# A change to a kernel

A Trainium2 kernel in raw Bass. Each change is traced through the code before it is run; then its result is given, and at the end why.

## The inputs

From the reference program:

~~~python
kernel_name = 'mk_xattn_ffn_d1_seqx_r4_ae4b90'
~~~

The reference program's inputs, by name, type and shape:

~~~text
x: float32 [4, 512, 512]
ctx_512: float32 [4, 512, 128]
L0_xattn_W0: float32 [8, 128, 64]
L0_xattn_a_self0: float32 [8, 64]
L0_xattn_a_neigh0: float32 [8, 64]
L0_xattn_b0: float32 [8, 64]
L0_xattn_W1: float32 [8, 512, 64]
L0_xattn_a_self1: float32 [8, 64]
L0_xattn_a_neigh1: float32 [8, 64]
L0_xattn_b1: float32 [8, 64]
L0_ffn_W1: float32 [2048, 512]
L0_ffn_W2: float32 [512, 2048]
~~~

## The kernel

This version passes the check below. Parts that the changes do not touch are left out, as marked.

~~~python
import concourse.bass as bass
from concourse import mybir
from contextlib import ExitStack
FP32 = mybir.dt.float32
FP16 = mybir.dt.float16
BF16 = mybir.dt.bfloat16
ALU = mybir.AluOpType
ACT = mybir.ActivationFunctionType
AX = mybir.AxisListType
P = 128
G, N, F_IN = 4, 512, 128
H, F_OUT = 8, 64
D = H * F_OUT
FF = 2048
RT = N // P
NT = G * RT
KD = D // P
# ... lines 18 to 22 left out
EPS = 1e-5
# ... lines 24 to 32 left out
    def add(self, ins):
        self.n += 1
        ins.then_inc(self.sem, 1)
def general_attention(nc, A, x2, ident, sb, pb, sem):
# ... lines 37 to 69 left out
    const_in, x_in, t_out, t_in = sem("g_const_in"), sem("g_x_in"), sem("g_t_out"), sem("g_t_in")
# ... lines 71 to 80 left out
    with nc.Block() as block:
        @block.sync
        def _(sp):
            sp.dma_start(W[0][:, 0, :], A["w0"]).then_inc(const_in, 16)
            sp.dma_start(W[1][:], A["w1"].rearrange("(c p) d -> p c d", p=P)).then_inc(const_in, 16)
            for l in range(2):
                for k in range(2):
                    sp.dma_start(a_bc[:, l, k, :], A["a"][l][k].partition_broadcast(P)).then_inc(const_in, 16)
                sp.dma_start(b_bc[:, l, :], A["b"][l].partition_broadcast(P)).then_inc(const_in, 16)
            with sp.Fori(0, G) as g:
                sp.wait_ge(x2_ready, 1 + g)
                sp.dma_start(xg[:], x_v[bass.ds(g, 1)].rearrange("o p t d -> (o p) t d")).then_inc(x_in, 16)
                sp.dma_start(ctxT[:, 0, :], A["ctxT"][bass.ds(g, 1)].rearrange("o f n -> (o f) n")).then_inc(x_in, 16)
# ... lines 94 to 99 left out
        def _(pool):
            nc.gpsimd.memset(half[:], -0.5).then_inc(half_set, 1)
            pool.wait_ge(half_set, 1)
            with pool.Fori(0, G) as g:
                pool.wait_ge(var_ready, g + 1)
                nc.gpsimd.tensor_tensor(rstd[:], tmp[:], half[:], ALU.pow).then_inc(rstd_ready, 1)
        @block.tensor
        def _(pe):
            pe.sem_inc(pT_mm, 1)
            pe.sem_inc(o_mm, 1)
            pe.wait_ge(v_ready, 1)
            with pe.Fori(0, G) as g:
                pe.wait_ge(x_in, 32 * g + 32)
# ... lines 113 to 167 left out
        def _(act):
            act.sem_inc(p_ready, 1)
            act.sem_inc(pT_ready, 1)
            with act.Fori(0, G) as g:
                for l in range(2):
# ... lines 173 to 180 left out
                    with act.Fori(0, H) as h:
                        for t in range(RT):
# ... lines 183 to 191 left out
                            nc.scalar.activation(prob[:, k, :], e_s[:, k, :], ACT.Exp, bias=nmx[:, k, 1:2],
                                                 accum_out=rsum[:, k, 0:1]).then_inc(p_ready, 1)
# ... lines 194 to 199 left out
        def _(dve):
            dve.sem_inc(o_ready, 1)
            dve.sem_inc(x2_ready, 1)
# ... lines 203 to 210 left out
            dve.sem_inc(v_ready, 1)
# ... lines 212 to 215 left out
            with dve.Fori(0, G) as g:
                link = Chain(dve, chain, before + g * per_all)
                dve.wait_ge(x_in, 32 * g + 32)
# ... lines 219 to 226 left out
                dve.sem_inc(var_ready, 1)
# ... lines 228 to 233 left out
                for l in range(2):
# ... lines 235 to 237 left out
                    dve.sem_inc(st_ready, 1)
                    outer = link.base + link.n
                    with dve.Fori(0, H) as h:
                        dve.wait_ge(t_in, 32 * g + 16 * (l + 1))
                        hl = Chain(dve, chain, outer + h * per_h)
                        for t in range(RT):
# ... lines 244 to 255 left out
                            dve.sem_inc(e_ready, 1)
# ... lines 257 to 259 left out
                            nc.vector.scalar_tensor_tensor(
                                out=o[:, t, bass.ds(h * F_OUT, F_OUT)], in0=psO[k][:], scalar=rsum[:, k, 1:2],
                                in1=b_bc[:, l, bass.ds(h * F_OUT, F_OUT)], op0=ALU.mult, op1=ALU.add).then_inc(o_ready, 1)
# ... lines 263 to 269 left out
                    if l == 0:
                        dve.sem_inc(h_ready, 1)
# ... lines 272 to 274 left out
def feed_forward(nc, A, x2, wq, wdeq, ident16, sb, pb, sem):
# ... lines 276 to 306 left out
    with nc.Block() as block:
        @block.gpsimd
        def _(pool):
            nc.gpsimd.memset(nhalf[:], -0.5).then_inc(half_set, 1)
            pool.wait_ge(half_set, 1)
            with pool.Fori(0, G) as g:
                pool.wait_ge(xvar, g + 1)
                nc.gpsimd.tensor_tensor(xrs[:], xve[:], nhalf[:], ALU.pow).then_inc(xrstd, 1)
        @block.sync
        def _(sp):
# ... lines 317 to 320 left out
            for j in range(2):
                sp.wait_ge(stored[j], 16 * (NT // 2))
        @block.tensor
        def _(pe):
            def transpose_x(g2, i2, n, first=False):
                pe.wait_ge(xq, g2 + 1)
                if not first:
                    pe.wait_ge(xqT_ready, n)
                for c in range(KD):
                    last = nc.tensor.transpose(ps_x[:, c * P:(c + 1) * P], q16_t(g2, i2)[:, c * P:(c + 1) * P], ident16[:])
                last.then_inc(xT, 1)
# ... lines 332 to 388 left out
        def _(act):
            def copy_xT(n, j, first=False):
                act.wait_ge(xT, n + 1)
                if not first:
                    act.wait_ge(f1, FC * (n - 1))
                nc.scalar.activation(xqT[:, j].rearrange("p c n -> p (c n)"), ps_x[:], ACT.Copy,
                                     bias=-ROUND16).then_inc(xqT_ready, 1)
            def silus(n, i, g, j, first=False):
                if i == 0:
                    act.wait_ge(xdq_ready, g + 1)
                if not first:
                    act.wait_ge(hq, n - 1)
                for c in range(FC):
                    act.wait_ge(f1, FC * n + c + 1)
                    nc.scalar.activation(hid[:, j, c * D:(c + 1) * D], ps_1[c % 2][:], ACT.Silu,
                                         scale=xdq[:, i:i + 1]).then_inc(silu, 1)
# ... lines 405 to 431 left out
        def _(dve):
            def dequant_x():
                nc.vector.tensor_scalar(xdq[:], xan[:], wdeq[:, 0:1], None, ALU.mult).then_inc(xdq_ready, 1)
            PER_X, PER_T = RT * 4 + 1 + 4, 4
            def prepare_x(g, link):
# ... lines 437 to 453 left out
                nc.vector.tensor_scalar(xve[:], xmv[:, :, 1], EPS, None, ALU.add).then_inc(xvar, 1)
# ... lines 455 to 466 left out
            def round_h(n, j, link, first=False):
# ... lines 468 to 474 left out
                nc.vector.tensor_scalar(h16[:, j, :], hid[:, j, :], ham[:, j, 2:3], ROUND16,
                                        ALU.mult, ALU.add).then_inc(hq, 1)
# ... lines 477 to 482 left out
            def result(n, j, first=False):
# ... lines 484 to 487 left out
                nc.vector.scalar_tensor_tensor(out=res[:, j, :], in0=ps_2[:], scalar=ham[:, j, 3:4], in1=xv,
                                               op0=ALU.mult, op1=ALU.add).then_inc(outr, 1)
# ... lines 490 to 521 left out
def wait(eng, sem, value):
    if not isinstance(value, int) or value > 0:
        eng.wait_ge(sem, value)
# ... lines 525 to 528 left out
def one_neighbour(nc, A, wq, wdeq, ident, ident16, verdict, sb, pb, sem):
    NS = 6
    PC = FF
    X = sb("x_all", [P, NT, D], FP32)
    raw = sb("w_raw", [P, NS, PC], FP32)
# ... lines 534 to 538 left out
    ones = sb("ones", [P, P], FP32)
    w0 = sb("w0", [P, D], FP32)
    w1 = sb("w1", [P, KD, D], FP32)
    b0T = sb("b0T", [P, KD], FP32)
# ... lines 543 to 554 left out
    junk = sb("squares", [P, D], FP32)
    sumsq = sb("x_sumsq", [P, NT], FP32)
# ... lines 557 to 567 left out
    phalf = sb("half", [P, 64], FP32)
    rest = sb("wait_carrier", [P, 1], FP32)
    q16 = sb("x_rounded", [P, 2, 2, D], FP16)
    xqT = sb("xqT", [P, 2, KD, P], BF16)
    hid = sb("hidden", [P, 2, FF], FP32)
    hmx = sb("h_chunk_max", [P, FC], FP32)
    ham = sb("h_absmax", [P, 2, 4], FP32)
    h16 = sb("h_rounded", [P, 2, FF], FP16)
    b1r = hid[0:96, 0, 0:2 * D].rearrange("p (k d) -> p k d", k=2)
# ... lines 577 to 593 stand in the diff
    ps_2 = pb("ps_2", [P, D], FP32)
    ps_g = [pb(f"ps_g{i}", [P, D], FP32) for i in range(2)]
    idx_dram = nc.dram_tensor("idx_scratch", [NT * P, 1], mybir.dt.uint32)
    idx_v = idx_dram.ap().rearrange("(g p t) o -> p g (t o)", g=G, t=RT)
    ctx_rows = A["ctx"].rearrange("g n f -> (g n) f")
    x_v = A["x"].rearrange("g (p t) d -> p g (t d)", t=RT)
    out_v = A["out"].rearrange("g (p t) d -> p g (t d)", t=RT)
    ff_v = [A["ff1"].rearrange("(c p) f -> p c f", p=P), A["ff2"].rearrange("(c p) d -> p c d", p=P)]
    names = ("id_set ones_set sel_set half_set chain summed wtotal scaled rounded clipped wq_done idx_ready "
             "b1_ready yT_mm yT_cp h0_mm e0 h0_done g1_mm e1 g1_done sq_done x2_done xvar xrstd xq xdq_ready "
             "xT xqT_ready f1 silu hq hTt hqT_a hqT_b f2 outr asq_done norm_sq norm_ready n_mm pow_in pow_out "
             "c_ready warmed c_mm v_in v_mm verdict_ready pow2_in pow2_out").split()
    S = {n: sem("s_" + n) for n in names}
    (id_set, ones_set, sel_set, half_set, chain, summed, wtotal, scaled, rounded, clipped, wq_done, idx_ready,
     b1_ready, yT_mm, yT_cp, h0_mm, e0, h0_done, g1_mm, e1, g1_done, sq_done, x2_done, xvar, xrstd, xq, xdq_ready,
     xT, xqT_ready, f1, silu, hq, hTt, hqT_a, hqT_b, f2, outr, asq_done, norm_sq, norm_ready, n_mm, pow_in, pow_out,
     c_ready, warmed, c_mm, v_in, v_mm, verdict_ready, pow2_in, pow2_out) = (S[n] for n in names)
    x_in = [sem(f"s_x_in{g}") for g in range(G)]
    ff_in = [[sem(f"s_ff_in{i}_{c}") for c in range(KD)] for i in range(2)]
    w0_in, w1_in, b_in, ctx_in, row_in = (sem(f"s_{n}") for n in ("w0_in", "w1_in", "b_in", "ctx_in", "row_in"))
    idx_out, cg_in = [sem("s_idx_out0"), sem("s_idx_out")], sem("s_cg_in")
    idx2_in = [sem(f"s_idx2_in{t}") for t in range(RT)]
    stored = [sem(f"s_stored{i}") for i in range(2)]
    def store_places(eng, g):
        eng.dma_start(idx_v[:, g, :], idx[:, g * RT:(g + 1) * RT, :].rearrange("p t o -> p (t o)")).then_inc(idx_out[min(g, 1)], 16)
# ... lines 619 to 622 left out
    with nc.Block() as block:
        @block.sync
        def _(sp):
            def load_x(g):
                sp.dma_start(X[:, g * RT:(g + 1) * RT, :].rearrange("p t d -> p (t d)"), x_v[:, g, :]).then_inc(x_in[g], 16)
            def load_piece(i, c):
                dst, src = raw[:, slot[i][c], :], ff_v[i]
                n = KD if i == 0 else KF
                src = src[:, c * n // KD:(c + 1) * n // KD, :].rearrange("p c f -> p (c f)") if i == 0 else \
                    src[:, c * n // KD:(c + 1) * n // KD, :]
                if i:
                    dst = dst.rearrange("p (c f) -> p c f", f=D)
                sp.dma_start(dst, src).then_inc(ff_in[i][c], 16)
            load_x(0)
            sp.dma_start(w0[:], A["w0"]).then_inc(w0_in, 16)
            sp.dma_start(b0T[:], A["b0T"]).then_inc(b_in, 16)
            sp.dma_start(b1[:], A["b"][1].partition_broadcast(96)).then_inc(b_in, 16)
# ... lines 640 to 670 stand in the diff
                    sp.wait_ge(outr, RT * g + t + 1)
                    sp.dma_start(out_v[:, bass.ds(g, 1), t * D:(t + 1) * D], res[:, j:j + 1, :]).then_inc(stored[j], 16)
            for j in range(2):
                sp.wait_ge(stored[j], 16 * (NT // 2))
        @block.gpsimd
        def _(pool):
            for n, i in enumerate((ident, ident16)):
# ... lines 678 to 683 left out
            nc.gpsimd.memset(phalf[:], 0.5).then_inc(half_set, 1)
            pool.wait_ge(half_set, 1)
            def second_places(g):
                if g:
                    pool.wait_ge(idx_ready, RT * (g + 1))
                    store_places(pool, g)
                    pool.wait_ge(idx_out[1], 16 * g)
                else:
                    pool.wait_ge(idx_out[0], 16)
                for t in range(RT):
                    n = RT * g + t
                    nc.gpsimd.indirect_dma_start(
                        out=idx2[:, n, :], out_offset=None, in_=idx_dram.ap(),
                        in_offset=bass.IndirectOffsetOnAxis(ap=idx[:, n, :], axis=0)).then_inc(idx2_in[t], 16)
            def gather(g):
                wait(pool, yT_mm, g)
                for t in range(RT):
                    pool.wait_ge(idx2_in[t], 16 * (g + 1))
                    nc.gpsimd.indirect_dma_start(
                        out=cg[:, t, :], out_offset=None, in_=ctx_rows,
                        in_offset=bass.IndirectOffsetOnAxis(ap=idx2[:, RT * g + t, :], axis=0)).then_inc(cg_in, 16)
            def add_x(n, j):
                pool.wait_ge(g1_done, n + 1)
                x = at(X, n)
                nc.gpsimd.tensor_tensor(x, x, gb[:, j, :], ALU.add).then_inc(x2_done, 1)
            def root(m):
                pool.wait_ge(xvar, m + 1)
                nc.gpsimd.tensor_tensor(xrs[:], xve[:], nhalf[:], ALU.pow).then_inc(xrstd, 1)
            second_places(0)
            gather(0)
            second_places(1)
            gather(1)
            for g in range(G):
                for t in range(RT):
                    if g and t == 2:
                        root(2 * g)
                    add_x(RT * g + t, t % 2)
                    if g == 0 and t == 2:
                        root(0)
                root(2 * g + 1)
# ... lines 724 to 733 stand in the diff
                pe.wait_ge(summed, 2 * i + 2)
                nc.tensor.matmul(ps_2[:, i:i + 1], ones[:], wsum[:, i:i + 1], start=True, stop=True).then_inc(wtotal, 1)
            def gat_transpose(g):
                wait(pe, g1_done, RT * g)
                pe.wait_ge(cg_in, 16 * RT * (g + 1))
                for t in range(RT):
                    last = nc.tensor.transpose(first_banks(g)[0][:, t * P:(t + 1) * P], cg[:, t, :], ident[:])
                last.then_inc(yT_mm, 1)
            def gat_first(g, pieces=range(KD)):
                for c in pieces:
                    if c == 0:
                        pe.wait_ge(yT_cp, g + 1)
                    if c >= 2 and not (isinstance(g, int) and g == 0):
                        pe.wait_ge(h0_done, KD * g + c - 1)
                    nc.tensor.matmul(first_banks(g)[1][c][:], w0[:, c * P:(c + 1) * P], yT[:],
                                     start=True, stop=True).then_inc(h0_mm, 1)
            def gat_second(g, tiles):
                for t in tiles:
                    if t == 0:
                        pe.wait_ge(h0_done, KD * (g + 1))
                    if t >= 2:
                        pe.wait_ge(g1_done, RT * g + t - 1)
                    ps = ps_g[(t + 1) % 2]
                    nc.tensor.matmul(ps[:], sel[:], b1p[:], start=True, stop=False)
                    for c in range(KD):
                        last = nc.tensor.matmul(ps[:], hT[:, c, t * P:(t + 1) * P], w1[:, c, :],
                                                start=False, stop=(c == KD - 1))
                    last.then_inc(g1_mm, 1)
            def transpose_x(n, i):
                if i % 2 == 0:
                    pe.wait_ge(xq, n // 2 + 1 if isinstance(n, int) else (n - i) // 2 + i // 2 + 1)
                wait(pe, xqT_ready, n)
                for c in range(KD):
                    last = nc.tensor.transpose(ps_x[:, c * P:(c + 1) * P],
                                               q16[:, i // 2, i % 2, c * P:(c + 1) * P], ident16[:])
                last.then_inc(xT, 1)
            w1q = wq[0][:].rearrange("p (c f) -> p c f", c=KD)
            w2q = wq[1][:].rearrange("p (c d) -> p c d", c=KF)
            def hidden(n, j):
# ... lines 773 to 775 left out
                for c in range(FC):
                    wait(pe, silu, FC * n + c - 1)
# ... lines 778 to 781 left out
            def transpose_h(n, j):
                pe.wait_ge(hq, n + 1)
                for b, copied in enumerate((hqT_a, hqT_b)):
                    wait(pe, copied, n)
# ... lines 786 to 790 left out
            def project(n, j, part):
                if part == 0:
                    wait(pe, outr, n)
# ... lines 794 to 799 left out
            def body(g, gat=True, final=False):
                for i in range(RT):
                    n = RT * g + i
                    transpose_h(n, i % 2)
                    if not (final and i == RT - 1):
                        hidden(n + 1, (i + 1) % 2)
                    if gat and i == 0:
                        gat_transpose(g + 1)
# ... lines 808 to 829 stand in the diff
            def slack_row():
                pe.wait_ge(v_in, 1)
# ... lines 832 to 840 stand in the diff
            pe.wait_ge(b1_ready, 1)
            gat_second(0, range(RT))
            weight_total(1)
            transpose_x(0, 0)
            transpose_x(1, 1)
# ... lines 846 to 848 left out
            body(0)
            with pe.Fori(1, G - 1) as g:
                body(g)
            body(G - 1, gat=False, final=True)
        @block.scalar
        def _(act):
            def sum_piece(i, c):
                act.wait_ge(ff_in[i][c], 16)
                wait(act, asq_done, KD * i + c)
                nc.scalar.activation(hid[:, 1, :], raw[:, slot[i][c], :], ACT.Abs,
                                     accum_out=wsums[:, i, c:c + 1]).then_inc(asq_done, 1)
            def round_piece(i, c):
                n = KD * i + c
                wait(act, wq_done, n - 1)
                nc.scalar.activation(w16[:, c % 2, :], raw[:, slot[i][c], :], ACT.Copy, scale=wscale[:, i:i + 1],
                                     bias=ROUND16).then_inc(rounded, 1)
            def copy_yT(g):
# ... lines 866 to 873 stand in the diff
                    nc.scalar.activation(E[:, (c + 1) % 2, :], first_banks(g)[1][c][:], ACT.Exp,
                                         bias=b0T[:, c:c + 1]).then_inc(e0, 1)
            def warm_silu():
                nc.scalar.activation(warm[0:1, 1:2], warm[0:1, 0:1], ACT.Silu).then_inc(warmed, 1)
            def gat_second(g, tiles):
                for t in tiles:
                    act.wait_ge(g1_mm, RT * g + t + 1)
                    nc.scalar.activation(E[:, (t + 1) % 2, :], ps_g[(t + 1) % 2][:], ACT.Exp).then_inc(e1, 1)
            def squares(g, tiles=range(RT)):
                act.wait_ge(x_in[g], 16)
                for t in tiles:
                    n = RT * g + t
                    wait(act, sq_done, n)
                    nc.scalar.activation(junk[:], X[:, n, :], ACT.Square,
                                         accum_out=sumsq[:, n:n + 1]).then_inc(sq_done, 1)
            def copy_xT(n, j):
                act.wait_ge(xT, n + 1)
                wait(act, f1, FC * (n - 1))
                nc.scalar.activation(xqT[:, j].rearrange("p c n -> p (c n)"), ps_x[:], ACT.Copy,
                                     bias=-ROUND16).then_inc(xqT_ready, 1)
            def silus(n, i):
                if i % 2 == 0:
                    act.wait_ge(xdq_ready, (n - i) // 2 + i // 2 + 1)
                wait(act, hq, n - 1)
                for c in range(FC):
                    act.wait_ge(f1, FC * n + c + 1)
                    nc.scalar.activation(hid[:, i % 2, c * D:(c + 1) * D], ps_1[c % 2][:], ACT.Silu,
                                         scale=xdq[:, i // 2, i % 2:i % 2 + 1]).then_inc(silu, 1)
            def copy_hT(n, j):
                act.wait_ge(hTt, 2 * n + 1)
                wait(act, f2, n - 1)
                nc.scalar.activation(hqT[:, j, 0:HK].rearrange("p c n -> p (c n)"), ps_h[0][:], ACT.Copy,
                                     bias=-ROUND16).then_inc(hqT_a, 1)
            def body(g, gat=True, final=False, between=()):
                for i in range(RT):
                    n = RT * g + i
# ... lines 910 to 937 stand in the diff
            act.wait_ge(idx_ready, RT)
# ... lines 939 to 974 stand in the diff
                link(nc.vector.max(top[:, n, :], X[:, n, :]))
                link(nc.vector.max_index(place[:, n % 2, :], top[:, n, :], X[:, n, :]))
                nc.vector.tensor_scalar(idx[:, n, :], place[:, n % 2, 0:1], float(N - 1), float(n // RT * N),
                                        ALU.min, ALU.add).then_inc(idx_ready, 1)
            def split_b1():
                dve.wait_ge(b_in, 32)
# ... lines 981 to 991 left out
            def weight_scale(i):
                dve.wait_ge(asq_done, KD * (i + 1))
                nc.vector.tensor_reduce(wsum[:, i:i + 1], wsums[:, i, :], AX.X, ALU.add).then_inc(summed, 2)
# ... lines 995 to 998 left out
            def clip_piece(i, c):
                dve.wait_ge(rounded, KD * i + c + 1)
                link(nc.vector.tensor_scalar(w16[:, c % 2, :], w16[:, c % 2, :], ROUND16 - 1, ROUND16 + 1,
                                             ALU.max, ALU.min))
                nc.vector.tensor_scalar(wq[i][:, c * PC:(c + 1) * PC], w16[:, c % 2, :], -ROUND16, None,
                                        ALU.add).then_inc(wq_done, 1)
            def gat_first(g):
                for c in range(KD):
                    k = (c + 1) % 2
                    ps = first_banks(g)[1][c]
                    dve.wait_ge(e0, KD * g + c + 1)
                    link(nc.vector.tensor_scalar(E[:, k, :], E[:, k, :], 1.0, -1.0, ALU.min, ALU.add))
                    nc.vector.scalar_tensor_tensor(out=hT[:, c, :], in0=ps[:], scalar=b0T[:, c:c + 1],
                                                   in1=E[:, k, :], op0=ALU.add, op1=ALU.max).then_inc(h0_done, 1)
            def gat_second(g, tiles):
                for t in tiles:
                    n = RT * g + t
                    k = (t + 1) % 2
                    dve.wait_ge(e1, n + 1)
                    link(nc.vector.tensor_scalar(E[:, k, :], E[:, k, :], 1.0, -1.0, ALU.min, ALU.add))
                    wait(dve, x2_done, n - 1)
                    nc.vector.tensor_tensor(gb[:, t % 2, :], ps_g[k][:], E[:, k, :], ALU.max).then_inc(g1_done, 1)
            def statistics(g, q):
# ... lines 1022 to 1029 left out
                nc.vector.tensor_scalar(xve[:], xmv[:, :, 1], EPS, None, ALU.add).then_inc(xvar, 1)
# ... lines 1031 to 1035 left out
            def round_x(g, q):
                dve.wait_ge(xrstd, 2 * g + q + 1)
                link(nc.vector.tensor_tensor(xan[:], xam[:], xrs[:], ALU.mult))
                link(nc.vector.tensor_scalar(xan[:], xan[:], QMIN_SCALE, 1.0 / QMAX, ALU.max, ALU.mult))
                link(nc.vector.reciprocal(xiv[:], xan[:]))
                link(nc.vector.tensor_tensor(xA[:], xiv[:], xrs[:], ALU.mult))
                wait(dve, silu, FC * (RT * (g - 1) + 2 * q + 2))
                nc.vector.tensor_scalar(xdq[:, q, :], xan[:], wdeq[:, 0:1], None, ALU.mult).then_inc(xdq_ready, 1)
                for t in range(2):
                    last = nc.vector.tensor_scalar(q16[:, q, t, :], xc[:, t, :], xA[:, t:t + 1], ROUND16,
                                                   ALU.mult, ALU.add)
                last.then_inc(xq, 1)
            def round_h(n, j):
# ... lines 1049 to 1056 left out
                wait(dve, hTt, 2 * (n - 1))
                nc.vector.tensor_scalar(h16[:, j, :], hid[:, j, :], ham[:, j, 2:3], ROUND16,
                                        ALU.mult, ALU.add).then_inc(hq, 1)
            def copy_hT(n, j):
                dve.wait_ge(hTt, 2 * n + 2)
                wait(dve, f2, n - 1)
                nc.vector.tensor_scalar(hqT[:, j, HK:KF].rearrange("p c n -> p (c n)"), ps_h[1][:], -ROUND16, None,
                                        ALU.add).then_inc(hqT_b, 1)
            def result(n, j):
                link(nc.vector.tensor_scalar(ham[:, j, 3:4], ham[:, j, 1:2], wdeq[:, 1:2], None, ALU.mult))
                dve.wait_ge(f2, n + 1)
                wait(dve, stored[j], 8 * (n - j))
                nc.vector.scalar_tensor_tensor(out=res[:, j, :], in0=ps_2[:], scalar=ham[:, j, 3:4], in1=at(X, n),
                                               op0=ALU.mult, op1=ALU.add).then_inc(outr, 1)
            def body(g, gat=True, final=False, between=()):
                for i in range(RT):
                    n = RT * g + i
                    if not (isinstance(n, int) and n == 0):
                        result(n - 1, (i - 1) % 2)
                    copy_hT(n, i % 2)
                    if not (final and i == RT - 1):
                        round_h(n + 1, (i + 1) % 2)
                    if gat and i == 0:
# ... lines 1080 to 1116 stand in the diff
                link(nc.vector.tensor_tensor(small[:, 5:6], small[:, 3:4], small[:, 1:2], ALU.mult))
                link(nc.vector.tensor_tensor(small[:, 6:7], small[:, 4:5], small[:, 5:6], ALU.add))
                nc.vector.tensor_scalar(small[:, 8:9], small[:, 6:7], 2.1 / -MASK_VAL, 256.0 / -MASK_VAL,
                                        ALU.mult, ALU.add).then_inc(c_ready, 1)
            def row_slack():
                dve.wait_ge(c_mm, 1)
                dve.wait_ge(pow2_out, 1)
                link(nc.vector.tensor_scalar(bnd[:], ps_g[0][:, 16:17], 2.0 ** -18, None, ALU.add))
                link(nc.vector.tensor_scalar(far[:, 0, :], top[:, :, 0], -1.0, None, ALU.mult))
                link(nc.vector.tensor_tensor(far[:, 0, :], far[:, 0, :], top[:, :, 0], ALU.max))
                link(nc.vector.tensor_scalar(far[:, 0, :], far[:, 0, :], 2.0 ** -19, None, ALU.mult))
                link(nc.vector.scalar_tensor_tensor(out=far[:, 0, :], in0=rms[:], scalar=bnd[:], in1=far[:, 0, :],
                                                    op0=ALU.mult, op1=ALU.add))
                link(nc.vector.tensor_tensor(far[:, 1, :], top[:, :, 0], top[:, :, 1], ALU.subtract))
                link(nc.vector.tensor_tensor(far[:, 1, :], far[:, 1, :], far[:, 0, :], ALU.subtract))
                nc.vector.tensor_reduce(slack[:], far[:, 1, :], AX.X, ALU.min).then_inc(v_in, 1)
            link = Chain(dve, chain)
            link.add(nc.vector.memset(ones[:], 1.0))
            dve.wait_ge(chain, link.n)
            dve.sem_inc(ones_set, 1)
            dve.wait_ge(x_in[0], 16)
            for t in range(RT):
# ... lines 1139 to 1168 stand in the diff
                link = Chain(dve, chain, base + (g - 1) * per_g)
# ... lines 1170 to 1179 stand in the diff
            result(NT - 1, (NT - 1) % 2)
            dve.wait_ge(verdict_ready, 1)
def attention_and_feed_forward(nc, A):
    with ExitStack() as ctx:
        def scope(c):
            return (lambda n, s, d: c.enter_context(nc.sbuf_tensor(n, s, d)),
                    lambda n, s, d: c.enter_context(nc.psum_tensor(n, s, d)),
                    lambda n: c.enter_context(nc.semaphore(n)))
        sb, pb, sem = scope(ctx)
        ident = sb("ident", [P, P], FP32)
# ... lines 1190 to 1196 left out
        with nc.If(proved == 0):
# ... lines 1198 to 1200 left out
            with ExitStack() as c:
                feed_forward(nc, A, x2, wq, wdeq, ident16, *scope(c))
def kernel(**inputs):
    import numpy as np
    import concourse.bacc as bacc
    from concourse.bass_utils import run_bass_kernel_spmd
    i = {k: np.asarray(v) for k, v in inputs.items()}
    arrays = {
        "x": i["x"],
        "ctx": i["ctx_512"],
        "ctxT": i["ctx_512"].transpose(0, 2, 1),
        "w0": i["L0_xattn_W0"].transpose(1, 0, 2).reshape(F_IN, D),
        "w1": i["L0_xattn_W1"].transpose(1, 0, 2).reshape(D, D),
# ... lines 1214 to 1222 stand in the diff
    nc = bacc.Bacc("TRN2", target_bir_lowering=False, num_devices=1)
    ap = {k: nc.dram_tensor(f"in_{k}", v.shape, mybir.dt.from_np(v.dtype), kind="ExternalInput").ap()
          for k, v in arrays.items()}
    out = nc.dram_tensor("out_0", (G, N, D), FP32, kind="ExternalOutput").ap()
    A = dict(ap, out=out, a=[[ap["as0"], ap["an0"]], [ap["as1"], ap["an1"]]], b=[ap["b0"], ap["b1"]])
    attention_and_feed_forward(nc, A)
    r = run_bass_kernel_spmd(nc, [{f"in_{k}": v for k, v in arrays.items()}], core_ids=[0])
    return r.results[0]["out_0"]
~~~

## The check

Each version is built for the chip and then run in the instruction-level simulator with its race detector on. The run must end, and the outputs must be finite and agree with the reference within bounds. A version can fail by a data race, a semaphore race, a deadlock, NaN or inf, wrong values, a read of memory that it has not written, or a refusal by the build. The simulator fills memory that was never written with NaN and refuses most reads of bytes that still belong to an earlier tile. The race detector takes semaphore waits and drains, with what follows from them, as order. Queue order serves between TensorE's matmuls and transposes, except in the row-tile case below; on another engine it does not order a compute instruction's write after an earlier compute instruction's read, whatever the distance. It also counts as data races, when nothing orders them, two engines on one PSUM bank and 32-partition quadrant, reads included; two matmuls from different row tiles of one tiling mode into one bank and quadrant; and two Pool instructions in which different Q7 cores both read or both write the same 16 partitions, the cores being counted from each operand's start partition. A wait on an engine's compute instruction covers its earlier compute instructions. Most reads of SBUF or PSUM bytes last written under another tensor's name are refused, padding included.

## Change 1, to the kernel above

~~~diff
--- before.py
+++ after.py
@@ -577,17 +577,21 @@
     b1h = h16[0:96, 0, 0:2 * D].bitcast(BF16).rearrange("p (k d) -> p k d", k=2)
     hqT = sb("hqT", [P, 2, KF, P], BF16)
     res = sb("result", [P, 2, D], FP32)
-    norms = sb("norms", [P, 10], FP32)
+    HA = 4 * H
+    norms = sb("norms", [P, 11], FP32)
+    asq = sb("a_squares", [HA, 1], FP32)
     rown = sb("ctx_norms", [P, NT], FP32)
-    sq0 = sb("squared_row", [1, 64], FP32)
-    rt0 = sb("root_row", [1, 64], FP32)
+    NSQ = 11 + HA
+    sq0 = sb("squared_row", [1, NSQ], FP32)
+    rt0 = sb("root_row", [1, NSQ], FP32)
+    hn = sb("head_norms", [1, 2, H], FP32)
     small = sb("small", [1, 16], FP32)
     warm = sb("warm", [1, 2], FP32)
     bnd = sb("bound", [P, 1], FP32)
     rms = sb("rms", [P, NT], FP32)
     far = sb("far", [P, 2, NT], FP32)
     slack = sb("slack", [P, 1], FP32)
-    a_row, b0_row = raw[0:1, 4, :], raw[0:1, 5, 0:D]
+    a_rows = raw[0:HA, 4, 0:F_OUT]
     ps_x = pb("ps_x", [P, D], FP16)
     ps_1 = [pb(f"ps_1_{i}", [P, D], FP32) for i in range(2)]
     ps_h = [pb(f"ps_h_{i}", [P, HK * P], FP16) for i in range(2)]
@@ -640,31 +644,30 @@
             load_piece(0, 0)
             sp.wait_ge(x_in[0], 16)
             load_piece(0, 1)
-            for c in range(2, KD):
-                sp.wait_ge(ff_in[0][c - 2], 16)
-                load_piece(0, c)
-            sp.wait_ge(ff_in[0][KD - 2], 16)
+            sp.wait_ge(idx_out[0], 16)
+            load_piece(0, 2)
+            sp.wait_ge(idx2_in[RT - 1], 16)
+            load_piece(0, 3)
+            sp.wait_ge(cg_in, 16 * RT)
+            sp.dma_start(w1[:], A["w1"].rearrange("(c p) d -> p c d", p=P)).then_inc(w1_in, 16)
             load_x(1)
-            sp.wait_ge(ff_in[0][KD - 1], 16)
-            sp.dma_start(w1[:], A["w1"].rearrange("(c p) d -> p c d", p=P)).then_inc(w1_in, 16)
+            sp.wait_ge(w1_in, 16)
+            load_piece(1, 0)
             sp.wait_ge(x_in[1], 16)
-            load_piece(1, 0)
-            sp.wait_ge(w1_in, 16)
             load_piece(1, 1)
-            sp.wait_ge(ff_in[1][0], 16)
-            load_x(2)
             for c in range(2, KD):
                 sp.wait_ge(rounded, c - 1)
-                sp.wait_ge(ff_in[1][c - 1] if c == 2 else x_in[2], 16)
+                sp.wait_ge(ff_in[1][c - 2], 16)
                 load_piece(1, c)
             sp.wait_ge(ff_in[1][2], 16)
+            load_x(2)
+            sp.wait_ge(ff_in[1][3], 16)
             load_x(3)
             sp.wait_ge(rounded, 3)
             sp.dma_start(raw[:, 2, :].rearrange("p (t f) -> p t f", f=F_IN),
                          A["ctx"].rearrange("g (t p) f -> p (g t) f", p=P)).then_inc(ctx_in, 16)
-            sp.wait_ge(rounded, KD + 2)
-            sp.dma_start(a_row, A["a_flat"]).then_inc(row_in, 16)
-            sp.dma_start(b0_row, A["b0row"]).then_inc(row_in, 16)
+            sp.wait_ge(rounded, KD + 1)
+            sp.dma_start(a_rows, A["a_rows"]).then_inc(row_in, 16)
             with sp.Fori(0, G) as g:
                 for t in range(RT):
                     j = t % 2
@@ -724,10 +727,12 @@
                 if g + 2 < G:
                     second_places(g + 2)
                     gather(g + 2)
-            pool.wait_ge(pow_in, 1)
-            nc.gpsimd.tensor_tensor(rt0[:], sq0[:], phalf[0:1, :], ALU.pow).then_inc(pow_out, 1)
+            pool.wait_ge(sq_done, NT)
+            nc.gpsimd.tensor_scalar(rms[:], sumsq[:], 1.0 / N, EPS, ALU.mult, ALU.add).then_inc(pow2_in, 1)
             pool.wait_ge(pow2_in, 1)
             nc.gpsimd.tensor_tensor(rms[:], rms[:], phalf[:, 0:NT], ALU.pow).then_inc(pow2_out, 1)
+            pool.wait_ge(pow_in, 1)
+            nc.gpsimd.tensor_tensor(rt0[:], sq0[:], phalf[0:1, 0:NSQ], ALU.pow).then_inc(pow_out, 1)
         @block.tensor
         def _(pe):
             def weight_total(i):
@@ -808,22 +813,23 @@
                         gat_first(g + 1, (0, 1))
                     if gat and i in (1, 2):
                         gat_second(g + 1, (2 * i - 2, 2 * i - 1))
+                    if final and i == 2:
+                        spread_bound()
                     project(n, i % 2, 0)
                     if final and i == RT - 1:
                         slack_row()
                     project(n, i % 2, 1)
+                    if not (final and i >= 2):
+                        transpose_x(n + 2, (i + 2) % RT)
                     if gat and i == 0:
                         gat_first(g + 1, (2, 3))
-                    if not (final and i >= 2):
-                        transpose_x(n + 2, (i + 2) % RT)
-                    if final and i == 1:
+                    if final and i == 0:
                         norm_sums()
-                    if final and i == 2:
-                        spread_bound()
             def norm_sums():
                 pe.wait_ge(norm_ready, 1)
-                nc.tensor.matmul(ps_g[0][0:1, 0:9], ones[:, 0:1], norms[:, 1:10], start=True, stop=True)
-                nc.tensor.transpose(ps_g[1][0:1, 0:P], norms[:, 0:1], ident[:]).then_inc(n_mm, 1)
+                nc.tensor.matmul(ps_g[0][0:1, 0:10], ones[:, 0:1], norms[:, 1:11], start=True, stop=True)
+                nc.tensor.transpose(ps_g[1][0:1, 0:P], norms[:, 0:1], ident[:])
+                nc.tensor.transpose(ps_g[1][0:1, P:P + HA], asq[:], ident[0:HA, 0:HA]).then_inc(n_mm, 1)
             def spread_bound():
                 pe.wait_ge(c_ready, 1)
                 nc.tensor.matmul(ps_g[0][:, 16:17], ones[0:1, :], small[0:1, 8:9], start=True, stop=True).then_inc(c_mm, 1)
@@ -832,9 +838,9 @@
                 nc.tensor.transpose(ps_g[1][0:1, 0:P], slack[:], ident[:]).then_inc(v_mm, 1)
             pe.wait_ge(id_set, 4)
             pe.wait_ge(ones_set, 1)
-            weight_total(0)
             pe.wait_ge(w0_in, 16)
             gat_transpose(0)
+            weight_total(0)
             gat_first(0)
             pe.wait_ge(w1_in, 16)
             pe.wait_ge(sel_set, 1)
@@ -866,8 +872,8 @@
                 act.wait_ge(yT_mm, g + 1)
                 wait(act, h0_mm, KD * g)
                 nc.scalar.copy(yT[:], first_banks(g)[0][:]).then_inc(yT_cp, 1)
-            def gat_first(g):
-                for c in range(KD):
+            def gat_first(g, pieces=range(KD)):
+                for c in pieces:
                     act.wait_ge(h0_mm, KD * g + c + 1)
                     if isinstance(g, int) and g == 0 and c >= 2:
                         act.wait_ge(h0_done, c - 1)
@@ -910,28 +916,49 @@
                     copy_hT(n, i % 2)
                     if not (final and i == RT - 1):
                         silus(n + 1, (i + 1) % RT)
+                    if i < len(between):
+                        between[i]()
                     if gat and i == 0:
                         copy_yT(g + 1)
-                        gat_first(g + 1)
+                        gat_first(g + 1, (0, 1))
                     if gat and i in (1, 2):
                         gat_second(g + 1, (2 * i - 2, 2 * i - 1))
-                    if gat and i < 3:
+                    if gat and i > 0 and i < 3:
                         act.wait_ge(warmed, 3 * g + i + 1)
                         warm_silu()
                     if not (final and i >= 2):
                         copy_xT(n + 2, i % 2)
-                    if i < len(between):
-                        between[i]()
+                    if gat and i == 0:
+                        gat_first(g + 1, (2, 3))
+                        act.wait_ge(warmed, 3 * g + i + 1)
+                        warm_silu()
+            def square(src, total):
+                if len(src.shape) == 2:
+                    out = junk[0:src.shape[0], 0:src.shape[1]]
+                else:
+                    out = junk[:, 0:src.shape[1] * src.shape[2]].rearrange("p (a b) -> p a b", b=src.shape[2])
+                nc.scalar.activation(out, src, ACT.Square, accum_out=total).then_inc(norm_sq, 1)
             def square_ctx():
                 act.wait_ge(ctx_in, 16)
-                nc.scalar.activation(raw[:, 3, :], raw[:, 2, :], ACT.Square).then_inc(norm_sq, 1)
-                nc.scalar.activation(junk[:], w0[:], ACT.Square, accum_out=norms[:, 1:2]).then_inc(norm_sq, 1)
-                nc.scalar.activation(raw[:, 0, :], w1[:].rearrange("p c d -> p (c d)"), ACT.Square).then_inc(norm_sq, 1)
-            def square_rows():
-                act.wait_ge(row_in, 32)
-                nc.scalar.activation(raw[0:1, 1, :], a_row, ACT.Square).then_inc(norm_sq, 1)
-                act.wait_ge(norm_sq, 4)
-                nc.scalar.activation(junk[0:1, :], b0_row, ACT.Square, accum_out=sq0[:, 1:2]).then_inc(norm_sq, 1)
+                act.wait_ge(sq_done, 2 * RT)
+                for n in range(NT):
+                    wait(act, norm_sq, n)
+                    square(raw[:, 2, n * F_IN:(n + 1) * F_IN], rown[:, n:n + 1])
+            def square_weights():
+                act.wait_ge(norm_sq, NT)
+                square(w0[:], norms[:, 1:2])
+                for h in range(H):
+                    act.wait_ge(norm_sq, NT + 1 + h)
+                    square(w1[:, :, h * F_OUT:(h + 1) * F_OUT], norms[:, 2 + h:3 + h])
+                act.wait_ge(norm_sq, NT + 1 + H)
+                square(b0T[:], norms[:, 10:11])
+                act.wait_ge(row_in, 16)
+                act.wait_ge(norm_sq, NT + 2 + H)
+                square(a_rows, asq[:])
+            def square_x():
+                act.wait_ge(norm_sq, NT + 3 + H)
+                squares(2)
+                squares(3)
             act.wait_ge(id_set, 5)
             warm_silu()
             squares(0)
@@ -939,36 +966,33 @@
             store_places(act, 0)
             for c in range(KD):
                 sum_piece(0, c)
+            copy_yT(0)
+            act.wait_ge(b_in, 32)
+            gat_first(0)
             act.wait_ge(scaled, 1)
-            for c in range(KD):
-                round_piece(0, c)
-            squares(1)
-            act.wait_ge(b_in, 32)
-            copy_yT(0)
-            gat_first(0)
             gat_second(0, (0,))
+            round_piece(0, 0)
+            round_piece(0, 1)
+            gat_second(0, (1,))
+            round_piece(0, 2)
+            round_piece(0, 3)
+            gat_second(0, (2,))
             sum_piece(1, 0)
-            squares(2, (0, 1))
-            gat_second(0, (1,))
             sum_piece(1, 1)
-            squares(2, (2, 3))
-            gat_second(0, (2,))
+            gat_second(0, (3,))
             sum_piece(1, 2)
             sum_piece(1, 3)
-            gat_second(0, (3,))
-            squares(3)
             copy_xT(0, 0)
+            squares(1)
+            copy_xT(1, 1)
+            silus(0, 0)
             act.wait_ge(scaled, 2)
-            round_piece(1, 0)
-            copy_xT(1, 1)
-            round_piece(1, 1)
-            silus(0, 0)
-            round_piece(1, 2)
-            round_piece(1, 3)
-            body(0)
+            for c in range(KD):
+                round_piece(1, c)
+            body(0, between=(lambda: None, square_ctx, square_weights, square_x))
             with act.Fori(1, G - 1) as g:
                 body(g)
-            body(G - 1, gat=False, final=True, between=(square_ctx, square_rows))
+            body(G - 1, gat=False, final=True)
         @block.vector
         def _(dve):
             def index(n):
@@ -1080,37 +1104,28 @@
                         gat_first(g + 1)
                     if gat and i in (1, 2):
                         gat_second(g + 1, (2 * i - 2, 2 * i - 1))
-                        statistics(g + 1, i - 1)
-                        round_x(g + 1, i - 1)
+                    if gat and i in (1, 3):
+                        statistics(g + 1, i // 2)
+                        round_x(g + 1, i // 2)
                     if i < len(between):
                         between[i]()
-            def norm_squares():
-                dve.wait_ge(norm_sq, 3)
-                link(nc.vector.tensor_reduce(rown[:], raw[:, 3, :].rearrange("p (t f) -> p t f", f=F_IN), AX.X, ALU.add))
-                link.add(nc.vector.tensor_reduce(norms[:, 0:1], rown[:], AX.X, ALU.max))
-                link.add(nc.vector.tensor_reduce(norms[:, 2:10], raw[:, 0, :].rearrange("p (c h o) -> p h c o", c=KD, o=F_OUT),
-                                                 AX.XY, ALU.add))
-            def row_squares():
-                dve.wait_ge(norm_sq, 5)
-                link(nc.vector.tensor_reduce(sq0[:, 16:48], raw[0:1, 1, :].rearrange("p (a o) -> p a o", o=F_OUT), AX.X, ALU.add))
-                dve.sem_inc(norm_ready, 1)
+            def norm_rows():
+                dve.wait_ge(norm_sq, NT + 3 + H)
+                nc.vector.tensor_reduce(norms[:, 0:1], rown[:], AX.X, ALU.max).then_inc(norm_ready, 1)
+            def squared_norms():
+                dve.wait_ge(n_mm, 1)
+                link.add(nc.vector.tensor_reduce(sq0[:, 0:1], ps_g[1][0:1, 0:P], AX.X, ALU.max))
+                link.add(nc.vector.tensor_copy(sq0[:, 1:2], ps_g[0][0:1, 9:10]))
+                link.add(nc.vector.tensor_copy(sq0[:, 2:10], ps_g[0][0:1, 1:9]))
+                link.add(nc.vector.tensor_copy(sq0[:, 10:11], ps_g[0][0:1, 0:1]))
+                link(nc.vector.tensor_copy(sq0[:, 11:NSQ], ps_g[1][0:1, P:P + HA]))
+                dve.sem_inc(pow_in, 1)
             def bound():
-                dve.wait_ge(n_mm, 1)
-                link.add(nc.vector.memset(sq0[:, 10:16], 0.0))
-                link.add(nc.vector.memset(sq0[:, 48:64], 0.0))
-                link.add(nc.vector.tensor_reduce(sq0[:, 0:1], ps_g[1][0:1, 0:P], AX.X, ALU.max))
-                link(nc.vector.tensor_copy(sq0[:, 2:10], ps_g[0][0:1, 1:9]))
-                link.add(nc.vector.tensor_copy(sq0[:, 10:11], ps_g[0][0:1, 0:1]))
-                link(nc.vector.tensor_scalar(rms[:], sumsq[:], 1.0 / N, EPS, ALU.mult, ALU.add))
-                dve.sem_inc(pow_in, 1)
-                dve.sem_inc(pow2_in, 1)
-            def bound_rest():
                 dve.wait_ge(pow_out, 1)
-                link(nc.vector.tensor_tensor(sq0[:, 48:56], rt0[:, 16:24], rt0[:, 24:32], ALU.add))
-                link(nc.vector.tensor_tensor(sq0[:, 56:64], rt0[:, 32:40], rt0[:, 40:48], ALU.add))
-                link(nc.vector.tensor_tensor(sq0[:, 56:64], sq0[:, 56:64], rt0[:, 2:10], ALU.mult))
-                link(nc.vector.tensor_reduce(small[:, 0:1], sq0[:, 48:56], AX.X, ALU.max))
-                link(nc.vector.tensor_reduce(small[:, 1:2], sq0[:, 56:64], AX.X, ALU.max))
+                a_norm = rt0[:, 11:NSQ].rearrange("p (l k h) -> p l k h", k=2, h=H)
+                link(nc.vector.tensor_tensor(hn[:], a_norm[:, :, 0], a_norm[:, :, 1], ALU.add))
+                link(nc.vector.tensor_tensor(hn[:, 1], hn[:, 1], rt0[:, 2:10], ALU.mult))
+                link(nc.vector.tensor_reduce(small[:, 0:2], hn[:], AX.X, ALU.max))
                 link(nc.vector.tensor_tensor(small[:, 2:3], rt0[:, 0:1], rt0[:, 10:11], ALU.mult))
                 link(nc.vector.tensor_tensor(small[:, 3:4], small[:, 2:3], rt0[:, 1:2], ALU.add))
                 link(nc.vector.tensor_tensor(small[:, 4:5], small[:, 2:3], small[:, 0:1], ALU.mult))
@@ -1139,30 +1154,37 @@
                 index(t)
             split_b1()
             weight_scale(0)
-            dve.wait_ge(x_in[1], 16)
-            for t in range(RT):
-                index(RT + t)
-                clip_piece(0, t)
             dve.wait_ge(w0_in, 16)
             gat_first(0)
-            dve.wait_ge(x_in[2], 16)
-            index(2 * RT)
-            for t in range(RT - 1):
-                gat_second(0, (t,))
-                index(2 * RT + t + 1)
+            dve.wait_ge(x_in[1], 16)
+            index(RT)
+            index(RT + 1)
+            gat_second(0, (0,))
+            index(RT + 2)
+            clip_piece(0, 0)
+            clip_piece(0, 1)
+            gat_second(0, (1,))
+            index(RT + 3)
+            clip_piece(0, 2)
+            clip_piece(0, 3)
+            gat_second(0, (2,))
             statistics(0, 0)
             gat_second(0, (3,))
             round_x(0, 0)
+            statistics(0, 1)
             weight_scale(1)
-            statistics(0, 1)
-            clip_piece(1, 0)
             round_x(0, 1)
-            clip_piece(1, 1)
             round_h(0, 0)
-            clip_piece(1, 2)
-            clip_piece(1, 3)
-            dve.wait_ge(x_in[3], 16)
-            body(0, between=[lambda t=t: index(3 * RT + t) for t in range(RT)])
+            for c in range(KD):
+                clip_piece(1, c)
+            dve.wait_ge(x_in[2], 16)
+            def index_rest(n):
+                index(n)
+                if n == 2 * RT + 2:
+                    dve.wait_ge(x_in[3], 16)
+                index(n + 1)
+            body(0, between=[lambda t=t: index_rest(2 * (RT + t)) for t in range(RT)])
+            norm_rows()
             base = link.n
             per_g = RT * (FC + 4) + KD + RT + 2 * (2 + 1 + 2 + 2 + 1) + 2 * 4
             with dve.Fori(1, G - 1) as g:
@@ -1170,10 +1192,7 @@
                 body(g)
                 assert link.n == per_g, (link.n, per_g)
             link = Chain(dve, chain, base + (G - 2) * per_g)
-            def bounds():
-                bound()
-                bound_rest()
-            body(G - 1, gat=False, final=True, between=(norm_squares, row_squares, bounds, row_slack))
+            body(G - 1, gat=False, final=True, between=(squared_norms, bound, row_slack))
             dve.wait_ge(v_mm, 1)
             link(nc.vector.tensor_reduce(small[:, 9:10], ps_g[1][0:1, 0:P], AX.X, ALU.min))
             nc.vector.tensor_scalar(verdict[:], small[:, 9:10], 0.0, None, ALU.is_gt).then_inc(verdict_ready, 1)
@@ -1214,9 +1233,9 @@
         "as0": i["L0_xattn_a_self0"].reshape(D), "an0": i["L0_xattn_a_neigh0"].reshape(D),
         "as1": i["L0_xattn_a_self1"].reshape(D), "an1": i["L0_xattn_a_neigh1"].reshape(D),
         "b0": i["L0_xattn_b0"].reshape(D), "b1": i["L0_xattn_b1"].reshape(D),
-        "b0T": i["L0_xattn_b0"].reshape(KD, P).T, "b0row": i["L0_xattn_b0"].reshape(1, D),
-        "a_flat": np.concatenate([i[f"L0_xattn_a_{k}{l}"].reshape(1, D) for l in range(2)
-                                  for k in ("self", "neigh")], axis=1),
+        "b0T": i["L0_xattn_b0"].reshape(KD, P).T,
+        "a_rows": np.concatenate([i[f"L0_xattn_a_{k}{l}"].reshape(H, F_OUT) for l in range(2)
+                                  for k in ("self", "neigh")]),
         "ff1": i["L0_ffn_W1"].T, "ff2": i["L0_ffn_W2"].T,
     }
     arrays = {k: np.ascontiguousarray(v) for k, v in arrays.items()}
~~~

### Trace

1. Hunks in order.
   - Buffers: `norms` 11 wide, new `asq`, `hn`; `sq0`, `rt0` become [1, 43]; `a_rows` is 32 rows of `raw` slot 4.
   - SP: pieces, `w1` and `x` are loaded in a new order with waits on `idx_out[0]`, `idx2_in[3]`, `cg_in`; one row DMA instead of two.
   - Pool: `rms` is computed by a Pool `tensor_scalar`; both roots come at the queue's end.
   - PE: `spread_bound`, `norm_sums`, `transpose_x` and `weight_total(0)` move; a third transpose goes into `ps_g[1]`.
   - ACT: squares use accumulators; the prologue is reordered; `between` moves to `body(0)`.
   - DVE: the prologue is reordered; `index(8..15)` go into `body(0)`; `statistics` and `round_x` run at i = 1 and 3; norms and bounds are rewritten.
   - Host: `a_rows` replaces `a_flat` and `b0row`.

2. SP prologue: can its new waits hang? `idx_out[0]` comes from ACT's `store_places(act, 0)`, after `act.wait_ge(idx_ready, RT)`, that is after DVE's index(0..3), which need only `x_in[0]`. Pool's `second_places(0)` then raises `idx2_in[3]` to 16 and `gather(0)` raises `cg_in` to 64. None of these needs a piece beyond (0,1). `gather(1)` adds to `cg_in` only after `wait(pool, yT_mm, 1)`, and PE raises that after its own wait for 64, so no foreign increment can fill SP's 64.

3. ACT and PE start: ACT's four `sum_piece(0, c)` need piece (0,3), which follows `idx2_in[3]`. `weight_total(0)` needs `summed` 2, from `asq_done` 4. `gat_transpose(0)` needs `cg_in` and `id_set`, and stands behind PE's waits on `ones_set` and `w0_in`. `copy_yT(0)` then proceeds, and `gat_first(0)` alternates with DVE's `gat_first(0)`, issued after `weight_scale(0)`. No cycle here. One thing stays open: the body of `first_banks` is left out, so whether `weight_total(0)`'s bank `ps_2` is among its banks cannot be told.

4. `raw` slot 4: the row load waits `rounded, KD + 1` = 5. The fifth `rounded` is `round_piece(1, 0)`. The slot table is left out; the printed waits (piece (1,2) after `rounded` 1, piece (1,3) after 2) fit slots 0 to 3 then 4, 5, 0, 1, so slot 4 is free by then.

5. `norm_sq` counts: 16 ctx tiles, then `w0` gives 17, eight heads give 25, `b0T` 26, `a_rows` 27. The waits are n, 16, 17+h, 25, 26 and finally 27 = `NT + 3 + H`. Each use of `junk` follows the previous one's completion. `square_ctx` first waits `sq_done` 8, closing the pair with `squares(1)`.

6. Pool's `rms`: `pool.wait_ge(sq_done, NT)` needs 16, and `squares(2)`, `squares(3)` give the last eight in `body(0)`. The pow waits `pow2_in` 1, so the read after write is ordered. Operands are all SBUF, which suits Pool.

7. DVE's first half: index(0..3) raise `idx_ready` to 4. After `gat_first(0)` come `index(RT)`, `index(RT + 1)`, then `gat_second(0, (0,))`, index 6, `gat_second(0, (1,))`, index 7: `idx_ready` is 8. Pool's `second_places(1)` waits `RT * 2` = 8. `gat_second(0, (2,))` waits `x2_done` 1, and Pool reaches `add_x(0)` only after `second_places(1)` and `gather(1)`. Index 7 is already issued before that tile, so this closes.

8. Pool, g = 0: `add_x(0)`, `add_x(1)`, `add_x(2)`, `root(0)`, `add_x(3)`, `root(1)`. Then `if g + 2 < G: second_places(g + 2)`, that is `second_places(2)`, whose first line is `pool.wait_ge(idx_ready, RT * (g + 1))` with g = 2: the value 12. Only after this and `gather(2)` does Pool reach g = 1, with `add_x(4)`, `add_x(5)`, `root(2)`.

9. Who raises `idx_ready` to 12? Before the change, index 8 to 11 stood ahead of `body(0)`. Now nothing past index 7 is in the prologue. They come from `between=[lambda t=t: index_rest(2 * (RT + t)) ...]`:
   - t = 0: index 8 and 9, count 10;
   - t = 1: index 10, the `x_in[3]` wait, index 11, count 12;
   - t = 2: 12 and 13; t = 3: 14 and 15.

10. DVE in `body(0)` by hand. At i = 0: `copy_hT(0)`, `round_h(1)`, `gat_first(1)`, then `between[0]`: count 10. At i = 1: `result(0)`, `copy_hT`, `round_h`, `gat_second(1, (0, 1))`. That call's waits on `x2_done` are n - 1 = 3 and 4, met by `add_x(0..3)`. Next, `if gat and i in (1, 3)` runs `statistics(1, 0)` and `round_x(1, 0)`. Only after both does `between[1]` run.

11. Does `round_x(1, 0)` need Pool beyond step 8's wait? Its first line is `dve.wait_ge(xrstd, 2 * g + q + 1)` = 3. `xrstd` gains one per `root`. `root(0)` and `root(1)` give 2; the third is `root(2)`, in Pool's g = 1 trip. Pool stands at `idx_ready` >= 12 with the count at 10. DVE stands at `xrstd` >= 3 (or earlier, in the left-out part of `statistics`, on the sum of tiles 4 and 5, which Pool also has not made). Index 10 and 11 lie behind that wait in DVE's own instruction stream. No other printed instruction raises `idx_ready` or `xrstd`. The wait is circular on every schedule.

12. Could Pool step past its wait? Each engine has its own program counter, as the Trainium skill's page "Trainium Architecture — The Big Picture" says, and takes its stream in order; `root(2)` follows `second_places(2)` there, so nothing overtakes it. The `gat` flag is True in `body(0)`, so the branch is taken.

13. Remaining places, briefly. `squared_norms` reads `ps_g` after `n_mm` 1. `pow_in` follows a chained copy, and all 43 elements of `sq0` are written: 0, 1, 2 to 9, 10, 11 to 42. `a_norm` is [1, 2, 2, 8], whose two slices match `hn` [1, 2, 8]. These come after the hang.

14. Weighing. The cycle between DVE's `round_x(1, 0)` and Pool's `second_places(2)` is fixed by printed counts (12 wanted, 10 reached; 3 wanted, 2 reached) and does not depend on timing. The bank question of step 3 is only possible and rests on left-out lines. The forecast is a deadlock in `body(0)` at i = 1.

Verdict before the run: it deadlocks (chance of passing: 3 in 100).

### Result

The version deadlocked.

~~~text
DeadlockException: Deadlock detected!
simulate(): machine quiescent with 14 timeline(s) still parked — deadlock:
  Core 0: DVE waits for PL, PL waits for DVE.
  The program has branches, so an instruction said to be still to come may never run.
  Core 0: DVE is stuck at I-2080 (BNStats, kernel.py:1048): s_x2_done (Sem122) is 4 and must be >= 6. PL I-249 (TensorTensor, kernel.py:711) would add 1, but comes 18 instructions after I-217, where PL is stuck; 11 more instructions would add to it.
  Core 0: PL is stuck at I-217 (DMACopy, kernel.py:622): s_idx_ready (Sem111) is 10 an
~~~

## Trying a fix

Steps 8 to 11 found it: DVE's `BNStats` needs `s_x2_done` 6 at 4, Pool's `second_places(2)` store needs `idx_ready` 12 at 10, and the message is cut there. The repair must issue index 10 and 11 before `statistics(1, 0)`; advancing every pair one place does so.

~~~diff
--- before.py
+++ after.py
@@ -1184,5 +1184,7 @@
                     dve.wait_ge(x_in[3], 16)
                 index(n + 1)
-            body(0, between=[lambda t=t: index_rest(2 * (RT + t)) for t in range(RT)])
+            index(2 * RT)
+            index(2 * RT + 1)
+            body(0, between=[lambda t=t: index_rest(2 * (RT + t)) for t in range(1, RT)])
             norm_rows()
             base = link.n
~~~

Tiles 8 and 9 come before `body(0)`, 10 and 11 at i = 0, so `idx_ready` reaches 12 before DVE waits for `x2_done` 6. Count 16 comes at i = 2; `index_rest(10)` still waits `x_in[3]` before tiles 12 to 15. The chain total is unchanged. The main risk is a fault after the hang, in the rewritten norms, or a bank race resting on left-out lines. Chance of passing: 83 in 100.

The patched version passed the check.

The run confirms that the patch cures the deadlock; the patched version was not run on a chip. "The repair must issue index 10 and 11 before `statistics(1, 0)`" is too strong: Pool could instead issue `second_places(2)` after `root(2)`. The patch gives up running index 8 and 9 inside `body(0)`: they now stand ahead of its `copy_hT(0)`. The rewritten norms passed only together with the rest.

## Why change 1 failed

The deciding rule, that each engine runs its own stream and meets others only through semaphores, is the Trainium skill's ("Trainium Architecture — The Big Picture"). In the passing kernel index 8 to 11 ran before `body(0)`, so the count that `second_places(2)` wants was reached without Pool's `add_x(4)`, `add_x(5)` or `root(2)`, which are queued behind it. A chip would hang too (not run).

The trace in hindsight. The forecast was right, and steps 8 to 11 decided it. The message shows DVE at the earlier of the two stops that step 11 allowed, inside `statistics`, whose first lines are left out. Recounted, steps 8 to 11 hold; step 1 lists index 12 to 15 among those that go into `body(0)`, where they already stood before the change. Step 4's slot table and step 3's `first_banks` rested on left-out lines. The patched version leaves both places as they were and passes, so the checker objects to neither; the bank question on a chip stays open.

To carry over. When work that raises a semaphore is moved later on one engine, find each wait for its new counts on the other engines, and check that nothing queued behind such a wait is needed, directly or through another engine, by the moved work's own engine before it gets there.
